# A change to a kernel

A Trainium2 kernel in raw Bass. Each change is traced through the code before it is run; then its result is given, and at the end why.

## The inputs

From the reference program:

~~~python
kernel_name = 'mk_decoder_preln_d1_seqx_r8_7953c6'
~~~

The reference program's inputs, by name, type and shape:

~~~text
x: float32 [32, 64, 512]
ctx_4096: float32 [32, 64, 512]
pos_BxS2: int32 [32, 64]
mask_BxSxS2_ik0: int32 [32, 64, 64]
L0_attn_w_qkv: float32 [768, 512]
L0_attn_b_qkv: float32 [768]
L0_attn_w_dense: float32 [512, 512]
L0_attn_b_dense: float32 [512]
L0_xattn_Wq: float32 [512, 4096]
L0_xattn_Wk: float32 [512, 1024]
L0_xattn_Wv: float32 [512, 1024]
L0_xattn_Wo: float32 [4096, 512]
L0_ffn_gate_q: int32 [1792, 512]
L0_ffn_gate_s: float32 [1792, 4]
L0_ffn_up_q: int32 [1792, 512]
L0_ffn_up_s: float32 [1792, 4]
L0_ffn_down_q: int32 [512, 1792]
L0_ffn_down_s: float32 [512, 14]
~~~

## The kernel

This version passes the check below. Parts that the changes do not touch are left out, as marked.

~~~python
from contextlib import ExitStack
import numpy as np
import concourse.bass as bass
from concourse import mybir
F32 = mybir.dt.float32
F32R = mybir.dt.float32r
F16 = mybir.dt.float16
I32 = mybir.dt.int32
U8 = mybir.dt.uint8
ALU = mybir.AluOpType
ACT = mybir.ActivationFunctionType
AX_X = mybir.AxisListType.X
P = 128
B, S, D = 32, 64, 512
T = B * S
TILES = T // P
GROUP = 4
GROUPS = TILES // GROUP
GT = GROUP * P
KT = D // P
# ... lines 21 to 30 left out
EPS = 1e-5
class Signal:
    def __init__(self, nc, ctx, name, per=0, step=1, base=0):
        self.sem = ctx.enter_context(nc.semaphore(name))
        self.per, self.step, self.base = per, step, base
    def at(self, turn, n):
        value = (turn * self.per + n + 1 + self.base) * self.step
        return max(value, self.base * self.step) if type(value) is int else value
    def ring(self, turn, n, slots):
        return self.at(turn, max(n - slots, -1))
    def back(self, turn, n, slots):
        assert self.base >= slots
        return self.at(turn, n - slots)
def start(eng, *signals):
    for signal in signals:
        assert signal.base > 0
        eng.sem_inc(signal.sem, signal.base * signal.step)
class Banks:
    def __init__(self, banks, order, readers):
        self.banks, self.order, self.readers = banks, order, readers
    def __getitem__(self, use):
        return self.banks[self.order.index(use) % len(self.banks)]
    def last_reads(self, turn, use):
        n = self.order.index(use) - len(self.banks)
        if n >= 0:
            return [(signal.sem, signal.at(turn, event)) for signal, event in self.readers(self.order[n])]
        return [(signal.sem, signal.at(turn, -1)) for old in self.order[-len(self.banks):] for signal, _ in self.readers(old)]
CONSTS = 6
def settle(eng, m):
    eng.sem_inc(m["settled"][eng.engine].sem, 1)
def split3(nc, out, wh, wl, xh, xl, first, last):
    nc.tensor.matmul(out, wh, xh, start=first, stop=False)
    nc.tensor.matmul(out, wh, xl, start=False, stop=False)
    return nc.tensor.matmul(out, wl, xh, start=False, stop=last)
def build(nc, io, out):
    KB = 1024
    BASE = 2 * KB
    outer = ExitStack()
    with outer:
        names = {}
        def at(name, kb, shape, dt):
            n = 1
            for s in shape:
                n *= s
            assert BASE + kb * KB + n * mybir.dt.size(dt) <= 229368, name
            names[name] = (kb, n)
            return nc.alloc_sbuf_tensor_at(name, [P, n], dt, offset=int(BASE + kb * KB))
        XR, XT, WR, ER, FR = 0, 32, 96, 128, 160
        x_res = at("x_res", XR, [TILES * D], F32)
        ident = at("ident", FR, [P], F32)
        small = at("small", FR + 0.5, [128], F32)
        mask8 = at("mask8", FR + 1, [B * S], U8)
        cosx = at("cosx", FR + 3, [T], F32)
        sinx = at("sinx", FR + 11, [T], F32)
        F0 = FR + 19
        stats = at("stats", FR + 61, [TILES * 6], F32)
        mv = at("mv", FR + 61.375, [TILES * 2], F32)
        rstd = at("rstd", FR + 61.5, [TILES], F32)
        kscr = nc.dram_tensor("k_scratch", (G, P, 2, T), F16, kind="Internal").ap()
        vscr = nc.dram_tensor("v_scratch", (T, G * HD_X), F32, kind="Internal").ap()
        q_b = small[:, 0:4]
        k_b = small[:, 4:8]
        q_bs = small[:, 8:12]
        k_bs = small[:, 12:16]
        hmask = small[:, 16:24]
        iota = small[:, 24:28]
        v_b = small[:, 28:29]
        xr = lambda tile: x_res[:, bass.ds(tile * D, D)]
        wqk_h = at("wqk_h", WR, [KT * 1024], F32R)
        wqk_l = at("wqk_l", WR + 16, [KT * 1024], F32R)
        wd_h = at("wd_h", XT, [KT * D], F32R)
        wd_l = at("wd_l", XT + 8, [KT * D], F32R)
        wv_h = at("wv_h", XT + 48, [KT * P], F32R)
        wv_l = at("wv_l", XT + 50, [KT * P], F32R)
        cos_a = at("cos_a", F0, [S], F32)
        sin_a = at("sin_a", F0 + 0.25, [S], F32)
        causal = at("causal", F0 + 0.5, [S], I32)
        bd_row = at("bd_row", F0 + 1.25, [D], F32)
        A0 = F0 + 3.25
        consts_in = Signal(nc, outer, "consts_in", step=16)
# ... lines 111 to 118 stand in the diff
            onehot = at("onehot", XT + 16, [4 * 512], F32R)
            tab_h = at("tab_h", XT + 24, [1024], F32R)
            tab_l = at("tab_l", XT + 28, [1024], F32R)
            mask_i = at("mask_i", ER + 24, [T], I32)
            psT = [ctx.enter_context(nc.psum_tensor(f"psT{n}", [P, 512], F32)) for n in range(4)]
            loaded = Signal(nc, ctx, "setup_loaded", step=16)
            pos_in = Signal(nc, ctx, "pos_in", step=16)
            mask_in = Signal(nc, ctx, "mask_in", step=16)
            x_in = Signal(nc, ctx, "x_in", step=16)
            w_in = [Signal(nc, ctx, f"w_in{r}", step=16) for r in range(RING)]
            w_hi = Signal(nc, ctx, "w_hi")
            w_lo = Signal(nc, ctx, "w_lo")
            poss = Signal(nc, ctx, "pos_ready")
            oh = Signal(nc, ctx, "onehot_ready")
            tabp = Signal(nc, ctx, "tables_in_psum")
            cosd = Signal(nc, ctx, "cos_ready")
            sind = Signal(nc, ctx, "sin_ready")
            dve = Signal(nc, ctx, "stats_step")
            rt = Signal(nc, ctx, "sqrt_ready")
            block = ctx.enter_context(nc.Block())
            chunks = []
            tabv = io["rope_x"].rearrange("(k p) n -> p k n", p=P)
            for k2 in range(2):
                chunks.append((tabv[:, 2 * k2:2 * k2 + 2, :], (2, 256), tab_h[:, k2 * 512:k2 * 512 + 512],
                               tab_l[:, k2 * 512:k2 * 512 + 512]))
            for k in range(KT):
                for h in range(2):
                    c = k * 1024 + h * 512
                    chunks.append((io["w_qkv"][k * P:(k + 1) * P, h * 512:(h + 1) * 512], None,
                                   wqk_h[:, c:c + 512], wqk_l[:, c:c + 512]))
            chunks.append((io["w_qkv"].rearrange("(k p) n -> p k n", p=P)[:, :, 1024:1152], (KT, P),
                           wv_h[:, :], wv_l[:, :]))
            for k in range(KT):
                chunks.append((io["w_dense"][k * P:(k + 1) * P, :], None,
                               wd_h[:, k * D:(k + 1) * D], wd_l[:, k * D:(k + 1) * D]))
            assert len(chunks) == NCH
            st = lambda c: stage[:, (c % RING) * 512:(c % RING) * 512 + 512]
            @block.sync
# ... lines 157 to 166 stand in the diff
                    sp.dma_start(dst, src).then_inc(w_in[c % RING].sem, 16)
            @block.scalar
            def _(act):
                act.dma_start(ident[:, :], io["ident"]).then_inc(consts_in.sem, 16)
                act.dma_start(small[:, 0:29], io["small"]).then_inc(consts_in.sem, 16)
                act.dma_start(cos_a[:, :], io["rope_self"][0]).then_inc(consts_in.sem, 16)
                act.dma_start(sin_a[:, :], io["rope_self"][1]).then_inc(consts_in.sem, 16)
                act.dma_start(causal[:, :], io["causal"]).then_inc(consts_in.sem, 16)
                act.dma_start(bd_row[:, :], io["b_dense"].partition_broadcast(P)).then_inc(consts_in.sem, 16)
                for b in range(2):
                    act.dma_start(mask_i[b * S:(b + 1) * S, :].rearrange("q (b k) -> q b k", k=S),
                                  io["mask"].rearrange("b q k -> q b k")).then_inc(mask_in.sem, 16)
# ... lines 179 to 193 stand in the diff
                nc.vector.tensor_scalar(pos_n[:, :], pos_f[:, :], 0.0, float(MAX_POS), ALU.is_lt, ALU.mult).then_inc(poss.sem, 1)
                v.wait_ge(poss.sem, poss.at(0, 1))
                nc.vector.tensor_tensor(pos_f[:, :], pos_f[:, :], pos_n[:, :], ALU.add).then_inc(poss.sem, 1)
                v.wait_ge(poss.sem, poss.at(0, 2))
                nc.vector.tensor_scalar(pos_f[:, :], pos_f[:, :], 0.0, float(MAX_POS - 1), ALU.max, ALU.min).then_inc(poss.sem, 1)
                v.wait_ge(poss.sem, poss.at(0, 3))
                for c, (src, shape, hi, lo) in enumerate(chunks):
                    v.wait_ge(w_hi.sem, w_hi.at(0, c))
# ... lines 202 to 222 stand in the diff
                v.wait_ge(dve.sem, 2 * TILES)
                nc.vector.tensor_scalar_add(rstd[:, :], mv[:, 1:2 * TILES:2], EPS).then_inc(dve.sem, 1)
                v.wait_ge(rt.sem, rt.at(0, 0))
                nc.vector.reciprocal(rstd[:, :], rstd[:, :]).then_inc(dve.sem, 1)
            @block.tensor
            def _(pe):
                pe.wait_ge(w_lo.sem, w_lo.at(0, 1))
# ... lines 230 to 242 stand in the diff
        cross_keys_values(nc, at, io, locals())
        ffn_rstd = Rstd(nc, outer, locals(), "f_ln")
        cross_attention(nc, at, io, locals())
        feed_forward(nc, at, io, out, locals())
def self_attention(nc, at, io, m):
    WR, XT, ER, A0 = m["WR"], m["XT"], m["ER"], m["A0"]
    wqk_h, wqk_l, wd_h, wd_l, wv_h, wv_l = (m[n] for n in ("wqk_h", "wqk_l", "wd_h", "wd_l", "wv_h", "wv_l"))
    xr, mv, rstd, stats, ident = m["xr"], m["mv"], m["rstd"], m["stats"], m["ident"]
    xt_h = at("xta_h", XT + 16, [KT * GT], F32R)
    xt_l = at("xta_l", XT + 24, [KT * GT], F32R)
    ct_h = at("cta_h", XT + 32, [2 * KT * P], F32R)
    ct_l = at("cta_l", XT + 36, [2 * KT * P], F32R)
    on = at("ona", XT + 40, [GROUP * D], F32)
    r16 = {n: at(n, A0 + 4 * i, [4 * GT], F16) for i, n in enumerate(("qa_h", "qa_l", "ka_h", "ka_l"))}
    A1 = A0 + 16
    t1 = at("t1a", A1, [2 * GT], F32)
    sw = at("swa", A1 + 4, [2 * GT], F32)
    VW = HD_SELF + 1
    va_h = at("va_h", A1 + 8, [GROUP * G * VW], F16)
    va_l = at("va_l", A1 + 9.125, [GROUP * G * VW], F16)
    v32 = at("v32a", A1 + 10.25, [GT], F32)
    xn = at("xna", A1 + 12.25, [2 * D], F32)
    rinv = at("rinv_a", A1 + 16.25, [16], F32)
    mx = at("mx_a", A1 + 16.5, [4 * 8], F32)
    qm_h = at("qm_h", ER, [2 * 2048], F16)
    qm_l = at("qm_l", ER + 8, [2 * 2048], F16)
    pr = at("pr_a", ER + 16, [4 * 512], F32)
    pt_h = at("pta_h", ER + 24, [4 * 512], F16)
    pt_l = at("pta_l", ER + 28, [4 * 512], F16)
    with ExitStack() as ctx:
        ps = [ctx.enter_context(nc.psum_tensor(f"psA{n}", [P, 512], F32)) for n in range(8)]
        psQ, psS, psP, psO = ps[0:2], ps[2:4], ps[4:6], ps[6:8]
        def sig(name, per):
            return Signal(nc, ctx, name, per, base=4)
        s_xn, s_xp, s_xh, s_xl = sig("a_xn", 4), sig("a_xnT_psum", 4), sig("a_xT_hi", 4), sig("a_xT_lo", 4)
        s_bd = sig("a_bias_added", 4)
        s_vp, s_v32, s_vt, s_vh, s_vl = sig("a_v_psum", 1), sig("a_v", 1), sig("a_v_turned", 1), sig("a_v_hi", 1), sig("a_v_lo", 1)
        s_qp = sig("a_proj_psum", 8)
        s_sw, s_t1, s_t2, s_r = sig("a_swapped", 8), sig("a_cos_term", 8), sig("a_sin_term", 8), sig("a_roped", 8)
        s_rh, s_rl = sig("a_roped_hi", 8), sig("a_roped_lo", 8)
        s_qmh, s_qml = sig("a_q_masked_hi", 16), sig("a_q_masked_lo", 16)
        s_S = sig("a_scores_psum", 16)
        s_fill, s_pred, s_mx, s_sub = sig("a_filled", 16), sig("a_causal", 16), sig("a_max", 16), sig("a_less_max", 16)
        s_exp, s_T, s_ones = sig("a_exp", 16), sig("a_pT_psum", 16), sig("a_v_ones", 0)
        s_ph, s_pl, s_O = sig("a_pT_hi", 16), sig("a_pT_lo", 16), sig("a_o_psum", 16)
        s_ri, s_on = sig("a_inv_sum", 8), sig("a_o_normal", 8)
        s_cp, s_ch, s_cl = sig("a_oT_psum", 4), sig("a_oT_hi", 4), sig("a_oT_lo", 4)
        s_Y, s_xr, s_st = sig("a_dense_psum", 4), sig("a_residual", 4), sig("a_stats", 4)
        block = ctx.enter_context(nc.Block())
        UNITS, FIRST = 16, 5
        LN, LN_T, LN_LO = (5, 5, 6, 7), (6, 6, 7, 8), (7, 7, 8, 9)
        PROJ = (10, 11, 12, 13, 14, 15, 17, 18)
        steps = []
        for s in range(FIRST, FIRST + UNITS):
            def unit(kind, lag, count=UNITS, every=1):
                for ahead in range(2):
                    n, off = divmod(s - ahead * UNITS - lag, every)
                    if off == 0 and 0 <= n < count:
                        steps.append((kind, n, ahead))
            unit("norm", 4, 8, 2)
            unit("turn", 1)
            unit("fill", -1)
            unit("score", -1)
            unit("split_pT", 2)
            unit("softmax", 0)
            if s == 18:
                steps.append(("v_turn", 0, 1))
            unit("pv", 2)
            unit("mask", -2)
            steps += [("rope", n, 1) for n in range(8) if PROJ[n] + 1 == s]
            steps += [("rope_lo", n, 1) for n in range(8) if PROJ[n] + 2 == s]
            steps += [("ln_lo", n, 1) for n in range(4) if LN_LO[n] == s]
            steps += [("ln", n, 1) for n in range(4) if LN[n] == s]
            steps += [("lnT", n, 1) for n in range(4) if LN_T[n] == s]
            if s == 9:
                steps.append(("v", 0, 1))
            if s == 10:
                steps.append(("v32", 0, 1))
            unit("dense", 16, 4)
            unit("y", 17, 4)
# ... lines 323 to 329 left out
        class Products:
# ... lines 331 to 333 left out
            def __getitem__(self, use):
                return psQ[self.uses.index(use) % 2]
            def last_reads(self, use):
                n = self.uses.index(use) - 2
# ... lines 338 to 358 left out
        def _(pe):
            start(pe, s_xp, s_vp, s_vt, s_qp, s_S, s_T, s_O, s_cp, s_Y)
            def step(i, kind, n, bank, use):
# ... lines 362 to 364 left out
                if kind == "lnT":
                    pe.wait_ge(s_xn.sem, s_xn.at(i, n))
                    for k in range(KT):
                        c = (n % 2) * D + k * P
# ... lines 369 to 427 left out
                if kind == "dense":
                    pe.wait_ge(s_on.sem, s_on.at(i, 6 + n // 2))
                    src = on[:, n * D:(n + 1) * D].rearrange("p (b g c) -> p b g c", b=2, g=2)
# ... lines 431 to 435 left out
                if kind == "y":
                    pe.wait_ge(s_cl.sem, s_cl.at(i, n))
                    for k in range(KT):
                        c = (n % 2) * 512 + k * P
                        last = split3(nc, bank[use][:, :], ct_h[:, c:c + P], ct_l[:, c:c + P],
                                      wd_h[:, k * D:(k + 1) * D], wd_l[:, k * D:(k + 1) * D], k == 0, k == KT - 1)
# ... lines 442 to 451 left out
        def _(act):
            start(act, s_xh, s_vh, s_sw, s_rh, s_exp, s_ph, s_ch, s_qml)
            def step(i, kind, n, bank, use):
                if kind == "lnT":
# ... lines 456 to 458 left out
                    nc.scalar.activation(dst, bank[use][:, :].rearrange("p (k t) -> p k t", k=KT), ACT.Copy).then_inc(s_xh.sem, 1)
                if kind == "v_turn":
# ... lines 461 to 463 left out
                    nc.scalar.activation(features(va_h), turned(bank[use]), ACT.Copy).then_inc(s_vh.sem, 1)
                if kind == "proj":
# ... lines 466 to 468 left out
                    nc.scalar.activation(sw[0:64, o:o + GT], bank[use][64:128, :], ACT.Copy)
                    nc.scalar.activation(sw[64:128, o:o + GT], bank[use][0:64, :], ACT.Copy).then_inc(s_sw.sem, 1)
                if kind == "rope":
# ... lines 472 to 476 left out
                    nc.scalar.activation(dst[:, j * GT:(j + 1) * GT], t1[:, o:o + GT], ACT.Copy).then_inc(s_rh.sem, 1)
                if kind == "mask":
                    act.wait_ge(s_rl.sem, s_rl.at(i, n // 4 * 2))
                    act.wait_ge(s_S.sem, s_S.back(i, n, 4))
                    mask_heads(lambda dst, src, h: nc.scalar.activation(dst, src, ACT.Copy, scale=h), "qa_l", qm_l, n
# ... lines 482 to 486 left out
                if kind == "turn":
# ... lines 488 to 490 left out
                    nc.scalar.activation(pt_h[:, o:o + 512], psP[n % 2][:, :], ACT.Copy).then_inc(s_ph.sem, 1)
                if kind == "dense":
# ... lines 493 to 495 left out
                    nc.scalar.activation(ct_h[:, c:c + 512], bank[use][:, :], ACT.Copy).then_inc(s_ch.sem, 1)
            program(act, step)
        @block.gpsimd
        def _(pool):
# ... lines 500 to 502 left out
            def step(i, kind, n, bank, use):
                if kind == "lnT":
                    pool.wait_ge(s_xn.sem, s_xn.at(i, n))
                    settle(pool, m)
                    nc.gpsimd.tensor_tensor(xr(i * 4 + n), xr(i * 4 + n), m["bd_row"][:, :], ALU.add).then_inc(s_bd.sem, 1)
# ... lines 508 to 525 left out
        def _(v):
            start(v, s_xn, s_xl, s_v32, s_vl, s_t1, s_t2, s_rl, s_qmh, s_pred, s_mx, s_pl, s_ri, s_on, s_cl, s_xr, s_st)
            def step(i, kind, n, bank, use):
                if kind == "ln":
# ... lines 530 to 532 left out
                    nc.vector.tensor_scalar(xn[:, (n % 2) * D:(n % 2 + 1) * D], xr(i * 4 + n), mcol, rcol,
# ... lines 534 to 588 left out
                if kind == "norm":
# ... lines 590 to 599 left out
                    for b in range(2):
                        dst = on[:, 2 * u * D:(2 * u + 2) * D].rearrange("p (t b j c) -> p t b j c", t=2, b=2, j=4)[:, :, b, j, :]
# ... lines 602 to 611 left out
                if kind == "y":
                    v.wait_ge(s_Y.sem, s_Y.at(i, n))
                    v.wait_ge(s_bd.sem, s_bd.at(i, n))
                    nc.vector.tensor_tensor(xr(i * 4 + n), bank[use][:, :], xr(i * 4 + n), ALU.add).then_inc(s_xr.sem, 1)
                    v.wait_ge(s_xr.sem, s_xr.at(i, n))
                    nc.vector.bn_stats(stats[:, bass.ds((i * 4 + n) * 6, 6)], xr(i * 4 + n)).then_inc(s_st.sem, 1)
            program(v, step)
            v.wait_ge(s_st.sem, s_st.at(0, TILES - 1))
def cross_keys_values(nc, at, io, m):
    WR, XT, ER, F0 = m["WR"], m["XT"], m["ER"], m["F0"]
    cosx, sinx, ident, kscr, vscr = m["cosx"], m["sinx"], m["ident"], m["kscr"], m["vscr"]
    wk_h = at("wkx_h", WR, [G * KT * P], F32R)
    wk_l = at("wkx_l", WR + 16, [G * KT * P], F32R)
    wv_h = at("wvx_h", ER, [KT * 1024], F32R)
    wv_l = at("wvx_l", ER + 16, [KT * 1024], F32R)
    ct_h = at("ctx_h", XT, [KT * GT], F32R)
    ct_l = at("ctx_l", XT + 8, [KT * GT], F32R)
    cin = at("ctx_in", F0, [4 * D], F32)
    RING = 4
    stage = at("stage_kv", F0 + 8, [RING * 512], F32)
# ... lines 632 to 635 left out
    with ExitStack() as ctx:
        ps = [ctx.enter_context(nc.psum_tensor(f"psK{n}", [P, 512], F32)) for n in range(4)]
        def sig(name, per, step=1):
            return Signal(nc, ctx, name, per, step, base=1)
        w_in = [sig(f"k_w_in{r}", 0, 16) for r in range(RING)]
# ... lines 641 to 665 left out
        st = lambda c: stage[:, (c % RING) * 512:(c % RING + 1) * 512]
        @block.sync
        def _(sp):
            start(sp, *c_in, *w_in, *s_ko, *s_vo)
            def load_ctx(tile, t):
                sp.dma_start(cin[:, t * D:(t + 1) * D], io["ctx"][bass.ds(tile * P, P), :]).then_inc(c_in[t].sem, 16)
            for t in range(4):
                load_ctx(t, t)
            for c, (src, a, hi, lo) in enumerate(chunks):
                sp.wait_ge(w_lo.sem, w_lo.at(0, c - RING))
                dst = st(c) if a == 1 else st(c).rearrange("p (a b) -> p a b", a=a)
                sp.dma_start(dst, src).then_inc(w_in[c % RING].sem, 16)
            def turn(i, more):
                for kind, n in steps:
                    if kind == "ct" and more:
                        sp.wait_ge(s_cp.sem, s_cp.at(i, n))
                        load_ctx((i + 1) * 4 + n, n)
                    if kind == "k":
                        sp.wait_ge(s_rl.sem, s_rl.at(i, n))
                        sp.dma_start(kscr[n][:, :, bass.ds(i * GT, GT)],
                                     ks[:, (n % 2) * 2 * GT:(n % 2 + 1) * 2 * GT].rearrange("p (a t) -> p a t", a=2)
                                     ).then_inc(s_ko[n % 2].sem, 16)
                    if kind == "v":
                        sp.wait_ge(s_v.sem, s_v.at(i, n))
                        sp.dma_start(vscr[bass.ds(i * GT + (n // 2) * P, P), (n % 2) * 512:(n % 2 + 1) * 512],
                                     vs[:, (n % 2) * 512:(n % 2 + 1) * 512]).then_inc(s_vo[n % 2].sem, 16)
            with sp.Fori(0, GROUPS - 1) as i:
                turn(i, True)
            turn(GROUPS - 1, False)
            for r in range(2):
                sp.wait_ge(s_ko[r].sem, s_ko[r].at(GROUPS, -1))
                sp.wait_ge(s_vo[r].sem, s_vo[r].at(GROUPS, -1))
        @block.gpsimd
        def _(pool):
            start(pool, s_t2)
            with pool.Fori(0, GROUPS) as i:
                for kind, n in steps:
                    if kind == "k":
# ... lines 704 to 706 left out
                        nc.gpsimd.tensor_tensor(sw[:, o:o + GT], sw[:, o:o + GT], sinx[:, bass.ds(i * GT, GT)],
                                                ALU.mult).then_inc(s_t2.sem, 1)
        @block.scalar
        def _(act):
            start(act, w_hi, s_ch, s_sw, s_rh, s_v)
            for c, (src, a, hi, lo) in enumerate(chunks):
                act.wait_ge(w_in[c % RING].sem, w_in[c % RING].at(0, c // RING))
                nc.scalar.activation(hi, st(c), ACT.Copy).then_inc(w_hi.sem, 1)
            norm.scalar(act)
            with act.Fori(0, GROUPS) as i:
                for kind, n in steps:
                    if kind == "ct":
# ... lines 719 to 721 left out
                        nc.scalar.activation(dst, bank[kind, n][:, :].rearrange("p (k t) -> p k t", k=KT),
                                             ACT.Copy).then_inc(s_ch.sem, 1)
                    if kind == "k":
# ... lines 725 to 727 left out
                        nc.scalar.activation(sw[0:64, o:o + GT], bank[kind, n][64:128, :], ACT.Copy)
                        nc.scalar.activation(sw[64:128, o:o + GT], bank[kind, n][0:64, :], ACT.Copy).then_inc(s_sw.sem, 1)
                    if kind == "v":
                        act.wait_ge(s_vp.sem, s_vp.at(i, n))
                        act.wait_ge(s_vo[n % 2].sem, s_vo[n % 2].at(i, n // 2 - 1))
                        nc.scalar.activation(vs[:, (n % 2) * 512:(n % 2 + 1) * 512], bank[kind, n][:, :],
                                             ACT.Copy).then_inc(s_v.sem, 1)
                        act.wait_ge(s_r.sem, s_r.at(i, n))
                        act.wait_ge(s_ko[n % 2].sem, s_ko[n % 2].at(i, n // 2 - 1))
                        nc.scalar.activation(ks[:, (n % 2) * 2 * GT:(n % 2) * 2 * GT + GT], t1[:, (n % 2) * GT:(n % 2 + 1) * GT],
                                             ACT.Copy).then_inc(s_rh.sem, 1)
        @block.vector
        def _(v):
# ... lines 741 to 744 left out
            for t in range(TILES):
                norm.aggregate(v, t)
            norm.vector(v)
            with v.Fori(0, GROUPS) as i:
                for kind, n in steps:
# ... lines 750 to 755 left out
                    if kind == "k":
# ... lines 757 to 759 left out
                        nc.vector.tensor_tensor(t1[:, o:o + GT], bank[kind, n][:, :], cosx[:, bass.ds(i * GT, GT)],
# ... lines 761 to 771 left out
        def _(pe):
            start(pe, s_cp, s_kp, s_vp)
            with pe.Fori(0, GROUPS) as i:
                for kind, n in steps:
                    for read, value in bank.last_reads(i, (kind, n)):
                        pe.wait_ge(read, value)
                    if kind == "ct":
                        pe.wait_ge(c_in[n].sem, c_in[n].at(i, 0))
                        for k in range(KT):
                            last = nc.tensor.transpose(bank[kind, n][:, k * P:(k + 1) * P],
                                                       cin[:, n * D + k * P:n * D + (k + 1) * P], ident[:, :])
# ... lines 783 to 798 left out
class Rstd:
    def __init__(self, nc, ctx, m, tag):
        self.nc, self.mv, self.rstd, self.stats = nc, m["mv"], m["rstd"], m["stats"]
        self.s_var, self.s_sqrt, self.s_rstd = (Signal(nc, ctx, f"{tag}_{n}") for n in ("var", "sqrt", "rstd"))
    def aggregate(self, v, t):
        self.nc.vector.bn_aggr(self.mv[:, 2 * t:2 * t + 2], self.stats[:, 6 * t:6 * t + 6]).then_inc(self.s_var.sem, 1)
    def vector(self, v):
        v.wait_ge(self.s_var.sem, TILES)
        self.nc.vector.tensor_scalar_add(self.rstd[:, :], self.mv[:, 1:2 * TILES:2], EPS).then_inc(self.s_var.sem, 1)
# ... lines 808 to 810 left out
    def scalar(self, act):
        act.wait_ge(self.s_var.sem, TILES + 1)
        self.nc.scalar.activation(self.rstd[:, :], self.rstd[:, :], ACT.Sqrt).then_inc(self.s_sqrt.sem, 1)
class Normalise:
    def __init__(self, nc, ctx, m, xt_h, xt_l, xn, banks, tag):
        self.nc, self.m, self.xt_h, self.xt_l, self.xn, self.banks = nc, m, xt_h, xt_l, xn, banks
        self.s_xn, self.s_xp, self.s_xh, self.s_xl = (Signal(nc, ctx, f"{tag}_{n}") for n in ("xn", "xnT_psum", "xT_hi", "xT_lo"))
# ... lines 818 to 821 left out
    def vector(self, v, kind, n):
        m, o = self.m, (n % 2) * D
        if kind == "ln":
            if n >= 2:
                v.wait_ge(self.s_xp.sem, n - 1)
            self.nc.vector.tensor_scalar(self.xn[:, o:o + D], m["xr"](n), m["mv"][:, 2 * n:2 * n + 1], m["rstd"][:, n:n + 1],
# ... lines 828 to 832 left out
    def scalar(self, act, kind, n):
        if kind == "lnT":
            act.wait_ge(self.s_xp.sem, n + 1)
            self.nc.scalar.activation(self.half(self.xt_h, n), self.bank(n).rearrange("p (k t) -> p k t", k=KT),
                                      ACT.Copy).then_inc(self.s_xh.sem, 1)
    def tensor(self, pe, kind, n):
        if kind == "lnT":
# ... lines 840 to 842 left out
            for k in range(KT):
                c = (n % 2) * D + k * P
# ... lines 845 to 856 left out
def cross_attention(nc, at, io, m):
    WR, XT, ER, F0 = m["WR"], m["XT"], m["ER"], m["F0"]
    cosx, sinx, ident, kscr, vscr, mask8 = (m[n] for n in ("cosx", "sinx", "ident", "kscr", "vscr", "mask8"))
    xr, stats = m["xr"], m["stats"]
    xt_h = at("xtx_h", XT, [KT * T], F32R)
    xt_l = at("xtx_l", XT + 32, [KT * T], F32R)
    w1_h, w1_l = at("wq_h", WR, [KT * 512], F32R), at("wq_l", WR + 8, [KT * 512], F32R)
    w2_h, w2_l = at("wo_h", WR + 16, [HPG * D], F32R), at("wo_l", WR + 24, [HPG * D], F32R)
    ot_h, ot_l = at("ot_h", ER, [GROUP * HPG * P], F32R), at("ot_l", ER + 8, [GROUP * HPG * P], F32R)
    q_h, q_l = at("q_h", ER + 16, [2 * HPG * GT], F16), at("q_l", ER + 24, [2 * HPG * GT], F16)
    RING = 4
    stage = at("stage_x", F0, [RING * 512], F32)
# ... lines 869 to 873 left out
    xn = at("xn_x", F0 + 32, [2 * D], F32)
    sums, rinv, mx = (at(f"{n}_x", F0 + 36 + 0.0625 * i, [16], F32) for i, n in enumerate(("sums", "rinv", "mx")))
    with ExitStack() as ctx:
        ps = [ctx.enter_context(nc.psum_tensor(f"psX{n}", [P, 512], F32)) for n in range(8)]
        psQ, psS, psP, psO, psY = ps[0:2], ps[2], ps[3], ps[4:6], ps[6:8]
        def sig(name, per, step=1):
            return Signal(nc, ctx, name, per, step, base=1)
        w_in = [sig(f"x_w_in{r}", 2, 16) for r in range(RING)]
# ... lines 882 to 901 left out
        def program(eng, step, prologue=lambda kind, n: None):
            for kind, n in tiles_through(0, 4) + [("w", c) for c in range(RING)] + [("ready", 4)]:
# ... lines 904 to 909 left out
            prologue("ready", TILES)
# ... lines 911 to 924 left out
        def _(sp):
            start(sp, *w_in, *kv_in)
            def load_w1(g, c):
                sp.dma_start(stage[:, c * 512:(c + 1) * 512], io["wq"][c * P:(c + 1) * P, bass.ds(g * 512, 512)]).then_inc(w_in[c].sem, 16)
            def load_w2(g, c):
                sp.dma_start(stage[:, c * 512:(c + 1) * 512], io["wo"][bass.ds(g * 512 + c * P, P), :]).then_inc(w_in[c].sem, 16)
            def load_kv(g, tg):
                r = tg % 2
                sp.dma_start(kt[:, r * 2 * GT:(r + 1) * 2 * GT].rearrange("p (a t) -> p a t", a=2),
                             kscr[bass.ds(g, 1), :, :, tg * GT:(tg + 1) * GT].rearrange("g p a t -> (g p) a t")
                             ).then_inc(kv_in[r].sem, 16)
                sp.dma_start(vt[:, r * 512:(r + 1) * 512].rearrange("p (t d) -> p t d", t=GROUP),
                             vscr[tg * GT:(tg + 1) * GT, bass.ds(g * HD_X, HD_X)].rearrange("(t p) d -> p t d", p=P)
                             ).then_inc(kv_in[r].sem, 16)
            for c in range(RING):
                load_w1(0, c)
            load_kv(0, 0)
            for c in range(RING):
                sp.wait_ge(w_lo.sem, w_lo.at(0, c))
                load_w2(0, c)
            def turn(i, more):
                for tg in range(GROUPS):
                    if tg == 1 and more:
                        for c in range(RING):
                            sp.wait_ge(w_lo.sem, w_lo.at(i, 4 + c))
                            load_w1(i + 1, c)
                    if tg == 3 and more:
                        for c in range(RING):
                            sp.wait_ge(w_lo.sem, w_lo.at(i + 1, c))
                            load_w2(i + 1, c)
                    if tg < GROUPS - 1 or more:
                        sp.wait_ge(s_O.sem, s_O.at(i, 2 * tg - 1))
# ... lines 957 to 960 left out
            with sp.Fori(0, G - 1) as i:
# ... lines 962 to 964 left out
        def _(pe):
            start(pe, s_qp, s_S, s_T, s_O, s_Y)
            def step(i, kind, tg, n, more):
# ... lines 968 to 1011 left out
                if kind == "Y":
# ... lines 1013 to 1017 left out
                    for h in range(HPG):
                        c = (n * HPG + h) * P
                        last = split3(nc, psY[n % 2][:, :], ot_h[:, c:c + P], ot_l[:, c:c + P],
                                      w2_h[:, h * D:(h + 1) * D], w2_l[:, h * D:(h + 1) * D], h == 0, h == HPG - 1)
                    last.then_inc(s_Y.sem, 1)
            program(pe, step, lambda kind, n: norm.tensor(pe, kind, n))
        def split_hi(act, turn, load, dst, c):
            act.wait_ge(w_in[c].sem, w_in[c].at(turn, load))
            nc.scalar.activation(dst[:, c * 512:(c + 1) * 512], stage[:, c * 512:(c + 1) * 512], ACT.Copy).then_inc(w_hi.sem, 1)
        def split_lo(v, turn, load, hi, lo, c):
            v.wait_ge(w_hi.sem, w_hi.at(turn, load * RING + c))
            sl = slice(c * 512, (c + 1) * 512)
            nc.vector.tensor_tensor(lo[:, sl], stage[:, sl], hi[:, sl].bitcast(F32), ALU.subtract).then_inc(w_lo.sem, 1)
        @block.scalar
        def _(act):
            start(act, w_hi, s_sw, s_rh, s_exp, s_pt, s_oh)
            def step(i, kind, tg, n, more):
# ... lines 1035 to 1040 left out
                if kind == "q":
# ... lines 1042 to 1045 left out
                    nc.scalar.activation(sw[0:64, o:o + GT], psQ[n % 2][64:128, :], ACT.Copy)
                    nc.scalar.activation(sw[64:128, o:o + GT], psQ[n % 2][0:64, :], ACT.Copy).then_inc(s_sw.sem, 1)
                if kind == "rope":
# ... lines 1049 to 1053 left out
                    nc.scalar.activation(dst[:, :, n, :], t1[:, (n % 2) * GT:(n % 2 + 1) * GT].rearrange("p (c q) -> p c q", q=S),
                                         ACT.Copy).then_inc(s_rh.sem, 1)
# ... lines 1056 to 1060 left out
                if kind == "T":
# ... lines 1062 to 1064 left out
                    nc.scalar.activation(pt[:, n * 512:(n + 1) * 512], psP[:, :], ACT.Copy).then_inc(s_pt.sem, 1)
                if kind == "PV":
# ... lines 1067 to 1069 left out
                    for b in range(2):
                        dst = ot_h[:, n * 1024:(n + 1) * 1024].rearrange("p (c q) -> p c q", q=P)[:, :, b * S:(b + 1) * S]
                        nc.scalar.activation(dst, psO[b][:, :].rearrange("p (c q) -> p c q", q=S), ACT.Copy).then_inc(s_oh.sem, 1)
# ... lines 1073 to 1078 left out
        def _(pool):
            start(pool, s_t2, s_fill, s_sub)
            def step(i, kind, tg, n, more):
                if kind == "q":
# ... lines 1083 to 1086 left out
                    nc.gpsimd.tensor_tensor(sw[:, o:o + GT], sw[:, o:o + GT], sinx[:, c:c + GT], ALU.mult).then_inc(s_t2.sem, 1)
# ... lines 1088 to 1098 left out
        def _(v):
            start(v, w_lo, s_t1, s_r, s_rl, s_pred, s_mx, s_sum, s_ri, s_nm, s_ol, s_xr, s_st)
            def step(i, kind, tg, n, more):
# ... lines 1102 to 1105 left out
                if kind == "q":
# ... lines 1107 to 1110 left out
                    nc.vector.tensor_tensor(t1[:, o:o + GT], psQ[n % 2][:, :], cosx[:, c:c + GT], ALU.mult).then_inc(s_t1.sem, 1)
# ... lines 1112 to 1157 left out
                if kind == "Y":
                    y = tg * 4 + n
                    v.wait_ge(s_Y.sem, s_Y.at(i, y))
                    nc.vector.tensor_tensor(xr(y), psY[n % 2][:, :], xr(y), ALU.add).then_inc(s_xr.sem, 1)
                    if not more:
                        v.wait_ge(s_xr.sem, s_xr.at(i, y))
                        nc.vector.bn_stats(stats[:, 6 * y:6 * y + 6], xr(y)).then_inc(s_st.sem, 1)
# ... lines 1165 to 1171 left out
            v.wait_ge(s_st.sem, s_st.at(0, TILES - 1))
def feed_forward(nc, at, io, out, m):
    WR, XT, ER, F0 = m["WR"], m["XT"], m["ER"], m["F0"]
    xr, x_res = m["xr"], m["x_res"]
    xt_h = at("xtf_h", XT, [KT * T], F32R)
    xt_l = at("xtf_l", XT + 32, [KT * T], F32R)
    wgu_h = [at(f"wgu_h{c}", o, [2 * KT * 256], F32R) for c, o in enumerate((WR, WR + 24))]
    wgu_l = [at(f"wgu_l{c}", o, [2 * KT * 256], F32R) for c, o in enumerate((WR + 8, ER + 16))]
    wdn_h = [at(f"wdn_h{c}", o, [2 * D], F32R) for c, o in enumerate((WR + 16, ER + 24))]
    wdn_l = [at(f"wdn_l{c}", o, [2 * D], F32R) for c, o in enumerate((WR + 20, ER + 28))]
    h_h, h_l = at("h_h", ER, [2 * 2 * GT], F32R), at("h_l", ER + 8, [2 * 2 * GT], F32R)
# ... lines 1183 to 1186 left out
    xn = at("xn_f", F0 + 28, [2 * D], F32)
    sg = at("silu", F0 + 32, [2 * GT], F32)
    hf = at("hf", F0 + 36, [2 * GT], F32)
    with ExitStack() as ctx:
        ps = [ctx.enter_context(nc.psum_tensor(f"psF{n}", [P, 512], F32)) for n in range(8)]
        psG, psU, psY = ps[0:2], ps[2:4], ps[4:6]
        def sig(name, per, step=1):
            return Signal(nc, ctx, name, per, step, base=1)
# ... lines 1195 to 1198 left out
        s_out = Signal(nc, ctx, "stored", 0, 16)
# ... lines 1200 to 1207 left out
        def program(eng, step, prologue):
# ... lines 1209 to 1217 left out
            prologue("ready", TILES)
# ... lines 1219 to 1236 left out
        def _(sp):
            start(sp, *w_in)
            def load(i, chunk, c):
                o = slice(c * 512, (c + 1) * 512)
                if c < 4:
                    q, s_ = (("gate_q", "gate_s"), ("up_q", "up_s"))[c // 2]
                    k = 2 * (c % 2)
                    sp.dma_start(q_st[:, o].rearrange("p (k n) -> p k n", k=2),
                                 io[q].rearrange("(k p) n -> p k n", p=P)[:, k:k + 2, bass.ds(i * 512 + chunk * 256, 256)]).then_inc(w_in[c].sem, 16)
                    sp.dma_start(s_st[:, o].rearrange("p (k n) -> p k n", k=2),
                                 io[s_][k:k + 2, bass.ds(i * 512 + chunk * 256, 256)].partition_broadcast(P)).then_inc(w_in[c].sem, 16)
                else:
                    sp.dma_start(q_st[:, o], io["down_q"][bass.ds(i * 512 + chunk * 256 + (c - 4) * P, P), :]).then_inc(w_in[c].sem, 16)
                    sp.dma_start(s_st[:, o], io["down_s"][bass.ds(i * 4 + chunk * 2 + (c - 4), 1), :].rearrange("a n -> (a n)").partition_broadcast(P)
# ... lines 1251 to 1253 left out
            with sp.Fori(0, FCH // 2) as i:
                for chunk in range(2):
                    for c in range(NCH):
                        sp.wait_ge(w_32.sem, w_32.at(i, chunk * NCH + c))
# ... lines 1258 to 1261 left out
            for y in range(TILES):
                sp.wait_ge(s_xr.sem, s_xr.at(FCH // 2, y))
                sp.dma_start(out[y * P:(y + 1) * P, :], xr(y)).then_inc(s_out.sem, 16)
            sp.wait_ge(s_out.sem, TILES * 16)
        @block.tensor
        def _(pe):
            start(pe, s_gp, s_up, s_Y)
            def step(i, kind, tg, n, more):
# ... lines 1270 to 1281 left out
                if kind == "Y":
# ... lines 1283 to 1287 left out
                    for k in range(2):
                        c = (tg % 2) * 1024 + k * GT + n * P
                        last = split3(nc, psY[n % 2][:, :], h_h[:, c:c + P], h_l[:, c:c + P],
                                      wdn_h[tg // GROUPS][:, k * D:(k + 1) * D], wdn_l[tg // GROUPS][:, k * D:(k + 1) * D], k == 0, k == 1)
# ... lines 1292 to 1294 left out
        def _(act):
            start(act, w_hi, s_sg, s_hh)
            def step(i, kind, tg, n, more):
                if kind == "w":
# ... lines 1299 to 1302 left out
                    nc.scalar.activation(halves(tg, n)[0], w32[:, (n % 2) * 512:(n % 2 + 1) * 512], ACT.Copy).then_inc(w_hi.sem, 1)
                if kind == "gu":
# ... lines 1305 to 1313 left out
                    nc.scalar.activation(h_h[:, c:c + GT], hf[:, o:o + GT], ACT.Copy).then_inc(s_hh.sem, 1)
# ... lines 1315 to 1320 left out
        def _(v):
            start(v, w_32, w_lo, s_h, s_hl, s_xr)
            def step(i, kind, tg, n, more):
# ... lines 1324 to 1342 left out
                if kind == "Y":
                    y = tg * 4 + n
                    v.wait_ge(s_Y.sem, s_Y.at(i, y))
                    nc.vector.tensor_tensor(xr(y % TILES), psY[n % 2][:, :], xr(y % TILES), ALU.add).then_inc(s_xr.sem, 1)
# ... lines 1347 to 1351 left out
def kernel(**inputs):
# ... lines 1353 to 1368 left out
    iota = (p[:, None] + P * np.arange(4)[None, :]).astype(np.float32)
    small = np.concatenate([bq, bk, bq[swap], bk[swap], hmask, iota, b[v_rows][:, None]], axis=1).astype(np.float32)
# ... lines 1371 to 1379 left out
    arrays = {
        "x": a["x"].reshape(T, D), "ctx": a["ctx_4096"].reshape(T, D), "pos": a["pos_BxS2"].reshape(T),
# ... lines 1382 to 1393 left out
    out = nc.dram_tensor("out_x", (T, D), F32, kind="ExternalOutput").ap()
    build(nc, io, out)
    r = run(nc, [{"in_" + n: v for n, v in arrays.items()}], core_ids=[0])
    return r.results[0]["out_x"].reshape(B, S, D)
~~~

## The check

Each version is built for the chip and then run in the instruction-level simulator with its race detector on. The run must end, and the outputs must be finite and agree with the reference within bounds. A version can fail by a data race, a semaphore race, a deadlock, NaN or inf, wrong values, a read of memory that it has not written, or a refusal by the build. The simulator fills memory that was never written with NaN and refuses most reads of bytes that still belong to an earlier tile. The race detector takes semaphore waits and drains, with what follows from them, as order. Queue order serves between TensorE's matmuls and transposes, except in the row-tile case below; on another engine it does not order a compute instruction's write after an earlier compute instruction's read, whatever the distance. It also counts as data races, when nothing orders them, two engines on one PSUM bank and 32-partition quadrant, reads included; two matmuls from different row tiles of one tiling mode into one bank and quadrant; and two Pool instructions in which different Q7 cores both read or both write the same 16 partitions, the cores being counted from each operand's start partition. A wait on an engine's compute instruction covers its earlier compute instructions. Most reads of SBUF or PSUM bytes last written under another tensor's name are refused, padding included.

## Change 1, to the kernel above

~~~diff
--- before.py
+++ after.py
@@ -111,8 +111,8 @@
         settled = {e.engine: Signal(nc, outer, n) for e, n in ((nc.gpsimd, "settled_pool"), (nc.vector, "settled_dve"))}
         with ExitStack() as ctx:
             NCH = 15
-            RING = 4
-            stage = at("stage0", ER, [RING * 512], F32)
+            RING = 8
+            stage = at("stage0", XT + 32, [RING * 512], F32)
             pos_i = at("pos_i", ER + 8, [T], I32)
             pos_f = at("pos_f", ER + 16, [T], F32)
             pos_n = at("pos_n", A0, [T], F32)
@@ -157,10 +157,11 @@
             def _(sp):
                 sp.dma_start(pos_i[:, :], io["pos"].partition_broadcast(P)).then_inc(pos_in.sem, 16)
                 xv = io["x"].rearrange("(t p) d -> p t d", p=P)
-                for q in range(GROUPS):
-                    sp.dma_start(x_res[:, q * 4 * D:(q + 1) * 4 * D].rearrange("p (t d) -> p t d", d=D),
-                                 xv[:, 4 * q:4 * q + 4, :]).then_inc(x_in.sem, 16)
                 for c, (src, shape, hi, lo) in enumerate(chunks):
+                    if c % 2 == 0 and c // 2 in range(1, 1 + GROUPS):
+                        q = c // 2 - 1
+                        sp.dma_start(x_res[:, q * 4 * D:(q + 1) * 4 * D].rearrange("p (t d) -> p t d", d=D),
+                                     xv[:, 4 * q:4 * q + 4, :]).then_inc(x_in.sem, 16)
                     if c >= RING:
                         sp.wait_ge(w_lo.sem, w_lo.at(0, c - RING))
                     dst = st(c) if shape is None else st(c).rearrange("p (a b) -> p a b", a=shape[0])
@@ -179,15 +180,19 @@
                 for c, (src, shape, hi, lo) in enumerate(chunks):
                     act.wait_ge(w_in[c % RING].sem, w_in[c % RING].at(0, c // RING))
                     nc.scalar.activation(hi, st(c), ACT.Copy).then_inc(w_hi.sem, 1)
-                    if c == 1:
-                        for q in range(GROUPS):
-                            act.wait_ge(tabp.sem, tabp.at(0, 2 * q))
-                            nc.scalar.activation(cosx[:, q * GT:(q + 1) * GT], psT[0][:, :], ACT.Copy).then_inc(cosd.sem, 1)
+                    if c >= 3 and c % 3 == 0:
+                        q = c // 3 - 1
+                        act.wait_ge(tabp.sem, tabp.at(0, 2 * q))
+                        nc.scalar.activation(cosx[:, q * GT:(q + 1) * GT], psT[2 * (q % 2)][:, :], ACT.Copy).then_inc(cosd.sem, 1)
                 act.wait_ge(dve.sem, TILES * 2 + 1)
                 nc.scalar.activation(rstd[:, :], rstd[:, :], ACT.Sqrt).then_inc(rt.sem, 1)
                 act.wait_ge(consts_in.sem, CONSTS * 16)
             @block.vector
             def _(v):
+                def one_hots(q):
+                    for k in range(4):
+                        nc.vector.tensor_scalar(onehot[:, k * 512:(k + 1) * 512], pos_f[:, q * GT:(q + 1) * GT],
+                                                iota[:, k:k + 1], None, ALU.is_equal).then_inc(oh.sem, 1)
                 v.wait_ge(pos_in.sem, pos_in.at(0, 0))
                 nc.vector.tensor_copy(pos_f[:, :], pos_i[:, :]).then_inc(poss.sem, 1)
                 v.wait_ge(poss.sem, poss.at(0, 0))
@@ -202,21 +207,20 @@
                     nc.vector.tensor_tensor(lo, st(c), hi.bitcast(F32), ALU.subtract).then_inc(w_lo.sem, 1)
                     if c == 1:
                         v.wait_ge(consts_in.sem, CONSTS * 16)
-                        for q in range(GROUPS):
-                            if q:
-                                v.wait_ge(tabp.sem, tabp.at(0, 2 * q - 1))
-                            for k in range(4):
-                                nc.vector.tensor_scalar(onehot[:, k * 512:(k + 1) * 512], pos_f[:, q * GT:(q + 1) * GT],
-                                                        iota[:, k:k + 1], None, ALU.is_equal).then_inc(oh.sem, 1)
-                            v.wait_ge(tabp.sem, tabp.at(0, 2 * q + 1))
-                            nc.vector.tensor_copy(sinx[:, q * GT:(q + 1) * GT], psT[1][:, :]).then_inc(sind.sem, 1)
+                        one_hots(0)
+                    if c >= 3 and c % 3 == 0:
+                        q = c // 3 - 1
+                        v.wait_ge(tabp.sem, tabp.at(0, 2 * q + 1))
+                        if q + 1 < GROUPS:
+                            one_hots(q + 1)
+                        nc.vector.tensor_copy(sinx[:, q * GT:(q + 1) * GT], psT[2 * (q % 2) + 1][:, :]).then_inc(sind.sem, 1)
+                    if c >= 2 and c < 2 + GROUPS:
+                        q = c - 2
+                        v.wait_ge(x_in.sem, x_in.at(0, q))
+                        for t in range(4 * q, 4 * q + 4):
+                            nc.vector.bn_stats(stats[:, 6 * t:6 * t + 6], xr(t)).then_inc(dve.sem, 1)
                 v.wait_ge(mask_in.sem, 32)
                 nc.vector.tensor_scalar(mask8[:, :], mask_i[:, :], 0.0, None, ALU.not_equal).then_inc(sind.sem, 1)
-                n = 0
-                for t in range(TILES):
-                    if t % 4 == 0:
-                        v.wait_ge(x_in.sem, x_in.at(0, t // 4))
-                    nc.vector.bn_stats(stats[:, 6 * t:6 * t + 6], xr(t)).then_inc(dve.sem, 1)
                 for t in range(TILES):
                     v.wait_ge(dve.sem, t + 1)
                     nc.vector.bn_aggr(mv[:, 2 * t:2 * t + 2], stats[:, 6 * t:6 * t + 6]).then_inc(dve.sem, 1)
@@ -230,13 +234,13 @@
                 for q in range(GROUPS):
                     pe.wait_ge(oh.sem, oh.at(0, 4 * q + 3))
                     for m in range(2):
-                        if q:
-                            pe.wait_ge((cosd, sind)[m].sem, (cosd, sind)[m].at(0, q - 1))
+                        if q >= 2:
+                            pe.wait_ge((cosd, sind)[m].sem, (cosd, sind)[m].at(0, q - 2))
                         for k in range(4):
                             c = k * 256 + m * P
-                            nc.tensor.matmul(psT[m][:, :], tab_h[:, c:c + P], onehot[:, k * 512:(k + 1) * 512],
+                            nc.tensor.matmul(psT[2 * (q % 2) + m][:, :], tab_h[:, c:c + P], onehot[:, k * 512:(k + 1) * 512],
                                              start=(k == 0), stop=False)
-                            last = nc.tensor.matmul(psT[m][:, :], tab_l[:, c:c + P], onehot[:, k * 512:(k + 1) * 512],
+                            last = nc.tensor.matmul(psT[2 * (q % 2) + m][:, :], tab_l[:, c:c + P], onehot[:, k * 512:(k + 1) * 512],
                                                     start=False, stop=(k == 3))
                         last.then_inc(tabp.sem, 1)
         self_attention(nc, at, io, locals())
~~~

### Trace

1. The hunks, in order.
 - Hunk 1: `RING` goes 4 to 8, and `stage0` moves from `ER` to `XT + 32`, at `[RING * 512]` F32. `w_in` therefore grows to 8 semaphores.
 - Hunk 2 (SP): the four `x_res` loads on `x_in` go between the chunk loads, at c = 2, 4, 6, 8.
 - Hunk 3 (ACT): the `cosx` copies move to c = 3, 6, 9, 12 and read `psT[2 * (q % 2)]`. `one_hots(q)` is defined for DVE.
 - Hunk 4 (DVE): the one-hots and `sinx` copies are spread over the chunk loop, and `bn_stats` moves to c = 2..5.
 - Hunk 5 (PE): the banks alternate between psT[0..1] and psT[2..3]. The `cosd`/`sind` waits lag by two groups.

2. Space for the stage. XT = 32, so `stage0` covers 64 to 80 KiB (8 * 512 * 4 = 16 KiB). Its neighbours in this scope are `wd_h` 32-40, `wd_l` 40-48, `onehot` 48-56, `tab_h` 56-60, `tab_l` 60-64, `wv_h` 80-82 and `wv_l` 82-84. `onehot` is 4 * 512 * 4 = 8 KiB, and `wv_h` starts at XT + 48 = 80. The new range touches both ends and overlaps neither. `wqk_h` starts at 96. In `self_attention`, `cta_h`, `cta_l` and `ona` reuse 64-80 under new names. The printed readers of `ct_h` and `on` wait on `s_cl` and `s_on`, which follow writes under those names. The old place at ER is taken by `qm_h` only later, so leaving it unwritten takes nothing from a reader.

3. Stage ring, with slot c % 8. SP fills chunks 0..7 without a wait. At c = 8 it runs `sp.wait_ge(w_lo.sem, w_lo.at(0, 0))`, which is w_lo >= 1, and then overwrites slot 0. w_lo reaches 1 when DVE has subtracted `st(0)`, and DVE did that after w_hi >= 1, so the ACT read of slot 0 is covered too. At c = 14 the wait is w_lo >= 7, and chunk 6 used slot 6. ACT waits `w_in[c % RING].at(0, c // RING)`: 16 for c = 0..7 and 32 for c = 8..14. Could two loads on one `w_in` be in flight together? The second is issued only after w_lo(c - 8), which lies behind the first one's full 16. No.

4. The x loads. x0 is issued before chunk 2, x1 before chunk 4, x2 before chunk 6. At c = 8 the x3 `dma_start` stands above `if c >= RING`, so no w_lo wait precedes it. DVE waits x_in >= 16 at c = 2, 32 at c = 3, 48 at c = 4 and 64 at c = 5. Can DVE at c = 5 block SP from issuing x3? SP needs nothing before x3, so it cannot. The slices agree: load q writes tiles 4q..4q+3, and `bn_stats` reads `range(4 * q, 4 * q + 4)`.

5. Can x_in >= 16 be met by parts of x0 and x1? The Trainium skill (DMA page) says that two DMAs in flight on one semaphore can fill each other's count, so on silicon the three lower waits are weak. SP has no wait between x0 and x1 in the new text. In the removed text the four loads were also issued back to back on SP with one `x_in`, and DVE waited 16, 32, 48, 64 in turn. The w_hi waits in front of those came from `w_in` semaphores, which say nothing about x loads. The set of increments that can meet each wait is therefore the same as before. What is new is timing: the waits come while loads may really be in flight. This stays the residual risk. Only the check's treatment of several loads on one issuing queue decides it, and that treatment accepted the same sharing.

6. PE and the one-hots. DVE at c = 1 issues `one_hots(0)`, so oh = 4. PE has w_lo >= 2 and oh >= 4, writes psT[0] and psT[1], and tabp goes to 1 and 2. At c = 3 DVE waits `tabp.at(0, 1)` = 2 and then overwrites `onehot` with q = 1. tabp = 2 is the completion of the last matmul of q = 0, whose earlier matmuls are covered, so all reads of the old one-hots are finished. At c = 6 the wait is 4 and at c = 9 it is 6, each before the next rewrite. At c = 12 it is 8, and `q + 1 < GROUPS` is false. oh ends at 16, matching PE's last wait `oh.at(0, 15)` = 16.

7. PSUM banks. The bank for q, m is 2 * (q % 2) + m:
 - q = 0 uses 0, 1
 - q = 1 uses 2, 3
 - q = 2 uses 0, 1
 - q = 3 uses 2, 3

 `psT` holds four [P, 512] F32 tensors, each a full 2 KiB bank. For q = 2, PE waits cosd >= 1 before bank 0 and sind >= 1 before bank 1; these are ACT's copy from psT[0] and DVE's copy from psT[1] of q = 0. For q = 3 the waits are cosd >= 2 and sind >= 2, for banks 2 and 3. Does PE writing q = 1 collide with ACT or DVE reading q = 0? The banks are 2, 3 against 0, 1, so no. ACT reads even banks and DVE odd ones. ACT's waits are tabp 1, 3, 5, 7 and DVE's 2, 4, 6, 8, each the exact matmul group that filled the bank read. Every group starts with `start=(k == 0)` in its own bank.

8. A cycle among the engines? DVE moved `one_hots(q + 1)` ahead of the `sinx` copy.
 - c = 3: ACT issues the hi copy before waiting tabp >= 1, so DVE gets w_hi = 4. PE q = 0 needs only oh = 4.
 - c = 6: tabp 3, 4 need oh = 8, given at c = 3, and no copy wait because q < 2.
 - c = 9: tabp 5, 6 need oh = 12 from c = 6, and cosd 1, sind 1 from c = 3.
 - c = 12: tabp 7, 8 need oh = 16 from c = 9, and cosd 2, sind 2 from c = 6.

 Every need lies at an earlier c. SP's ring waits trail by eight chunks. There is no cycle.

9. Count on `dve`. The 16 `bn_stats` bring it to 16 by c = 5, and the `bn_aggr` waits run 1..16. The aggregates bring it to 32 = 2 * TILES and the variance add to 33. ACT waits `TILES * 2 + 1` = 33. The stats precede the first wait that reads them. All increments of `dve` come from DVE.

10. Inputs of the earlier one-hots. `pos_f` is final after poss >= 4, waited before the loop. `iota` arrives under consts_in >= 96 at c = 1, and that wait is kept before `one_hots(0)`. `tab_h` and `tab_l` are chunks 0 and 1, which PE holds on w_lo >= 2. The operands are legal as written: DVE and ACT read PSUM, and the loads write SBUF.

11. Weighing. No fault was found on the ring, banks, one-hots or counts, and no cycle. The riskiest new access is the early `bn_stats` on `xr(t)`, held by `v.wait_ge(x_in.sem, x_in.at(0, q))` with issue preceding any SP wait. The shared `x_in` is the one doubt, with the same increment set as before. Next is the rewrite of psT[0], closed by `at(0, q - 2)`. The forecast is a pass.

Verdict before the run: it passes the check (chance of passing: 86 in 100).

### Result

The version failed with a semaphore race.

~~~text
SemaphoreRace: DVE (I-193) waits for semaphore $106 x_in >= 32, which can be met by SP (I-85) (incremented it to 32) and also by SP (I-91) (incremented it to 64): on hardware the wait may pass after either.
~~~

## Trying a fix

Step 5 names this fault but wrongly trusts the old acceptance. `x_in >= 32`, for `q = 1`, should mean loads 0 and 1; the increment to 64 is load 3's, which no SP wait holds back. A repair needs one semaphore per load, since four loads need four independent counts.

~~~diff
--- before.py
+++ after.py
@@ -125,5 +125,5 @@
             pos_in = Signal(nc, ctx, "pos_in", step=16)
             mask_in = Signal(nc, ctx, "mask_in", step=16)
-            x_in = Signal(nc, ctx, "x_in", step=16)
+            x_in = [Signal(nc, ctx, f"x_in{q}", step=16) for q in range(GROUPS)]
             w_in = [Signal(nc, ctx, f"w_in{r}", step=16) for r in range(RING)]
             w_hi = Signal(nc, ctx, "w_hi")
@@ -162,5 +162,5 @@
                         q = c // 2 - 1
                         sp.dma_start(x_res[:, q * 4 * D:(q + 1) * 4 * D].rearrange("p (t d) -> p t d", d=D),
-                                     xv[:, 4 * q:4 * q + 4, :]).then_inc(x_in.sem, 16)
+                                     xv[:, 4 * q:4 * q + 4, :]).then_inc(x_in[q].sem, 16)
                     if c >= RING:
                         sp.wait_ge(w_lo.sem, w_lo.at(0, c - RING))
@@ -217,5 +217,5 @@
                     if c >= 2 and c < 2 + GROUPS:
                         q = c - 2
-                        v.wait_ge(x_in.sem, x_in.at(0, q))
+                        v.wait_ge(x_in[q].sem, x_in[q].at(0, 0))
                         for t in range(4 * q, 4 * q + 4):
                             nc.vector.bn_stats(stats[:, 6 * t:6 * t + 6], xr(t)).then_inc(dve.sem, 1)
~~~

Each `x_in[q]` gets one increment of 16 from the load of tiles 4q to 4q+3, and DVE waits for that full 16 before their `bn_stats`. No other load can meet the wait. The cost is three more semaphores in the setup scope, far fewer than the attention scope holds. The shared `consts_in` and `mask_in` are waited only at their totals. A fault hidden behind this one remains possible, but the rest of the trace shows none. Chance of passing: 90 in 100.

The patched version passed the check.

The run confirms that one semaphore per load removes the race and that nothing else in the change fails the check; the patched version was not run on a chip. This is a cure: each DVE wait counts one load's full 16. All four loads, their places and the early `bn_stats` are kept. "four loads need four independent counts" overstates it: chunk 2's completion already covers load 0. Keeping the one semaphore and running the `bn_stats` of load q at c = 2q + 2, where that chunk's completion covers load q, should also close the fault; that was not run.

## Why change 1 failed

The deciding rule is on the Trainium skill's DMA page: a load posts its 16 as separate engine increments, so loads in flight together can fill one another's count. While a counted load is not yet known to have landed, another load's increment that the wait did not count is safe only when it is ordered after the wait or after the counted increments.

Before the change, DVE reached its x waits after w_hi for chunk 14, whose load SP issued behind every x load. Now at c = 3 DVE has w_hi >= 4, which covers chunk 3 and hence x0 but not x1. At c = 4 it covers x1 but not x2. SP's first wait, at c = 8, stands after x3, so later loads may be in flight at both waits. On a chip `bn_stats` could then read tiles 4..7 or 8..11 before they land.

The trace in hindsight. Step 5 raised the exact fault and closed it wrongly: "The set of increments that can meet each wait is therefore the same as before." It took the `w_in` semaphores to "say nothing about x loads". The DMA page says that a semaphore increment lands only after every earlier write from that SDMA engine, across its queues.

These 128-partition loads use all 16 engines, so a full `w_in` for chunk 14 implied in the passing kernel that every x load had landed. Placing x1 to x3 between the chunk loads and moving the `bn_stats` to c = 2..5 together removed that cover. Neither move alone would have: with the loads still ahead of chunk 0 any full `w_in` would cover them, and with the `bn_stats` still after the loop chunk 14 would. Laying step 4's SP order beside DVE's c = 3 would have shown it.

Step 5's "that treatment accepted the same sharing" fails with it: the check had accepted the sharing with chunk 14's cover in place, not at these earlier waits. Step 11 repeated "the same increment set". Step 5's "three lower waits are weak" is too broad for the first one, which chunk 2's completion covers.

To carry over. When waits on a semaphore shared by several DMAs move earlier, or the DMAs move later, list which of them can be in flight at each intermediate wait and which other completed load used to prove them landed. If a later one that is not ordered after the counted increments can be in flight while a counted one is not yet known to have landed, its partial increments can stand in for the missing ones and meet the wait.
